# A change to a kernel

A Trainium2 kernel in Tile for eight cores. Each change is traced through the code before it is run; then its result is given, and at the end why.

## The inputs

From the reference program:

~~~python
kernel_name = 'mk_prb_d1_jaxref_r4_5be171'
~~~

The reference program's inputs, by name, type and shape, before any split over the cores:

~~~text
L0_attn_x: bfloat16 [8, 512, 256]
L0_attn_WQ: bfloat16 [256, 256]
L0_attn_WK: bfloat16 [256, 256]
L0_attn_WV: bfloat16 [256, 256]
L0_attn_WO: bfloat16 [256, 256]
L0_ffn_Wq: bfloat16 [16, 256, 64]
L0_ffn_Wk: bfloat16 [16, 256, 64]
L0_ffn_Wv: bfloat16 [16, 8, 256, 64]
L0_ffn_Wo: bfloat16 [16, 8, 64, 256]
L0_ffn_Wsel_v: bfloat16 [16, 8, 256]
L0_ffn_Wsel_o: bfloat16 [16, 8, 256]
L0_ffn_ln1_g: bfloat16 [256]
L0_ffn_ln1_b: bfloat16 [256]
L0_ffn_ln2_g: bfloat16 [256]
L0_ffn_ln2_b: bfloat16 [256]
L0_ffn_W1: bfloat16 [256, 1024]
L0_ffn_b1: bfloat16 [1024]
L0_ffn_W2: bfloat16 [1024, 256]
L0_ffn_b2: bfloat16 [256]
~~~

## The kernel

This version passes the check below.

~~~python
import numpy as np
import concourse.bass as bass
import concourse.tile as tile
from concourse import mybir
from concourse.masks import make_identity
FP32 = mybir.dt.float32
BF16 = mybir.dt.bfloat16
ACT = mybir.ActivationFunctionType
ALU = mybir.AluOpType
AX = mybir.AxisListType
SHIFT = 16.0
def input_shard_spec():
    return {"L0_attn_x": (("core_a", "core_b", "hbm"), None, None)}
def _rope_tables():
    half = 16
    inv = 10000.0 ** (-np.arange(half, dtype=np.float64) / half)
    ang = np.arange(512, dtype=np.float64)[None, :] * inv[:, None]
    cos = np.tile(np.cos(ang), (8, 1)).astype(np.float32)
    sin = np.tile(np.sin(ang), (8, 1)).astype(np.float32)
    return cos, sin
def kernel(tc, ins, outs):
    nc = tc.nc
    out = outs[0]
    x_d = ins["L0_attn_x"]
    cos_np, sin_np = _rope_tables()
    cos_d = nc.inline_tensor(cos_np, name="rope_cos")
    sin_d = nc.inline_tensor(sin_np, name="rope_sin")
    from contextlib import ExitStack
    with ExitStack() as es:
        def sb(name, bufs=1):
            return es.enter_context(tc.sbuf_pool(name=name, bufs=bufs))
        const = sb("const")
        wts = sb("wts")
        act = sb("act")
        wvp = sb("wvp", 6)
        wop = sb("wop", 3)
        gbp = sb("gbp", 4)
        work = sb("work", 2)
        ypool = sb("ypool", 2)
        vpool = sb("vpool", 5)
        ppool = sb("ppool", 2)
        small = sb("small", 4)
        dram = es.enter_context(tc.tile_pool(name="dram", bufs=1, space=bass.MemoryType.DRAM))
        early_es = ExitStack()
        early = early_es.enter_context(tc.sbuf_pool(name="early", bufs=1))
        early2 = early_es.enter_context(tc.sbuf_pool(name="early2", bufs=2))
        psA = es.enter_context(tc.psum_pool(name="psA", bufs=1))
        ps2 = es.enter_context(tc.psum_pool(name="ps2", bufs=2))
        def ld(out_, in_):
            return nc.sync.dma_start(out=out_, in_=in_)
        ident = const.tile([128, 128], BF16, name="ident")
        make_identity(nc, ident[:])
        ones = const.tile([128, 64], BF16, name="ones")
        nc.gpsimd.memset(ones[:], 1.0)
        tie = const.tile([128, 16, 8], FP32, name="tie")
        for e in range(8):
            nc.gpsimd.memset(tie[:, :, e], -1e-6 * e)
        epsb = const.tile([128, 1], FP32, name="epsb")
        nc.gpsimd.memset(epsb[:], 1e-5)
        shb = const.tile([128, 1], FP32, name="shb")
        nc.gpsimd.memset(shb[:], -SHIFT)
        nc.scalar.preload_act_table_set("natural_log_exp_and_others")
        xs = act.tile([128, 4, 256], BF16, name="xs")
        ld(xs[:], x_d[0].rearrange("(t p) d -> p t d", p=128))
        wsel = wts.tile([128, 2, 256], BF16, name="wsel")
        ld(wsel[:, 0, :], ins["L0_ffn_Wsel_v"].rearrange("h e d -> (h e) d"))
        ld(wsel[:, 1, :], ins["L0_ffn_Wsel_o"].rearrange("h e d -> (h e) d"))
        wk = early.tile([128, 16, 2, 64], BF16, name="wk")
        wq = early.tile([128, 16, 2, 64], BF16, name="wq")
        wqr = early.tile([128, 2, 4, 256], BF16, name="wqr")
        wkr = early.tile([128, 2, 4, 256], BF16, name="wkr")
        def load_qk_w(w_, n_):
            ld(w_[:].rearrange("a h j p -> a h (j p)"),
               ins[n_].rearrange("h (a j) p -> a h (j p)", j=2))
        def perm_qk_w(copy, wr, w_):
            for part in range(2):
                copy(wr[:, :, part, :].rearrange("a j (h i) -> a j h i", h=16),
                     w_[:, :, :, 16 * part:16 * part + 16].rearrange("a h j i -> a j h i"))
            copy(wr[:, :, 2:4, :].rearrange("a j c m -> a j (c m)").rearrange("a j (h i) -> a j h i", h=16),
                 w_[:, :, :, 32:64].rearrange("a h j i -> a j h i"))
        cos = const.tile([128, 512], BF16, name="cos")
        sin = const.tile([128, 512], BF16, name="sin")
        nc.gpsimd.dma_start(out=cos[:], in_=cos_d[:])
        nc.gpsimd.dma_start(out=sin[:], in_=sin_d[:])
        wv_t = {}
        def load_wv(h):
            t = wvp.tile([128, 8, 128], BF16, name="wv")
            ld(t[:], ins["L0_ffn_Wv"][h].rearrange("e (a j) p -> a e (j p)", j=2))
            wv_t[h] = t
        load_qk_w(wk, "L0_ffn_Wk")
        load_wv(0)
        load_wv(1)
        load_qk_w(wq, "L0_ffn_Wq")
        w1q = wts.tile([128, 2, 256], BF16, name="w1q")
        w1k = wts.tile([128, 2, 256], BF16, name="w1k")
        w1v = wts.tile([128, 2, 256], BF16, name="w1v")
        for w_, n_ in ((w1q, "L0_attn_WQ"), (w1k, "L0_attn_WK"), (w1v, "L0_attn_WV")):
            ld(w_[:], ins[n_].rearrange("(a j) c -> a j c", j=2))
        w1o = wts.tile([128, 4, 256], BF16, name="w1o")
        nc.gpsimd.memset(w1o[:], 0.0)
        wo_src = ins["L0_attn_WO"].rearrange("(g i r) c -> i r g c", g=4, i=4, r=16)
        for i in range(4):
            ld(w1o[32 * i:32 * i + 16, :, :], wo_src[i])
        w1qp = wts.tile([128, 2, 16, 32], BF16, name="w1qp")
        w1kp = wts.tile([128, 2, 16, 32], BF16, name="w1kp")
        for wp, w_ in ((w1qp, w1q), (w1kp, w1k)):
            nc.gpsimd.memset(wp[:], 0.0)
        load_wv(2)
        load_wv(3)
        V1 = act.tile([128, 4, 16, 32], BF16, name="V1")
        nc.gpsimd.memset(V1[:], 0.0)
        man = tc.manual_schedule(engines={mybir.EngineType.PE, mybir.EngineType.Activation, mybir.EngineType.DVE,
                                          mybir.EngineType.Pool})
        man.__enter__()
        def ln_stats(src_ap):
            st = small.tile([128, 6], FP32, name="bst")
            nc.vector.bn_stats(out=st[:], in_=src_ap)
            mv = small.tile([128, 2], FP32, name="bmv")
            nc.vector.bn_aggr(out=mv[:], in_=st[:])
            lg = small.tile([128, 1], FP32, name="blg")
            nc.scalar.activation(out=lg[:], in_=mv[:, 1:2], func=ACT.Ln, bias=epsb[:])
            rs = small.tile([128, 1], FP32, name="brs")
            nc.scalar.activation(out=rs[:], in_=lg[:], func=ACT.Exp, scale=-0.5)
            return mv, rs
        xn = act.tile([128, 4, 256], FP32, name="xn")
        xT = act.tile([128, 2, 512], BF16, name="xT")
        xTl = act.tile([128, 2, 512], BF16, name="xTl")
        wselT = wts.tile([128, 2, 256], BF16, name="wselT")
        pw = ps2.tile([128, 2, 256], BF16, name="Y")
        for g in range(2):
            for j in range(2):
                nc.tensor.transpose(pw[:, j, 128 * g:128 * g + 128], wsel[:, g, j::2], ident[:])
        nc.vector.tensor_copy(wselT[:], pw[:])
        for t in range(4):
            mv, rs = ln_stats(xs[:, t, :])
            nc.vector.tensor_scalar(out=xn[:, t, :], in0=xs[:, t, :], scalar1=mv[:, 0:1], scalar2=rs[:],
                                    op0=ALU.subtract, op1=ALU.mult)
            xhi = work.tile([128, 256], BF16, name="xhi")
            xlo = work.tile([128, 256], BF16, name="xlo")
            nc.vector.tensor_copy(xhi[:], xn[:, t, :])
            nc.vector.tensor_sub(xlo[:], xn[:, t, :], xhi[:])
            pt = ps2.tile([128, 2, 2, 128], BF16, name="S")
            for k, src in ((0, xhi), (1, xlo)):
                for j in range(2):
                    nc.tensor.transpose(pt[:, k, j, :], src[:, j::2], ident[:])
            nc.vector.tensor_copy(xT[:, :, 128 * t:128 * t + 128], pt[:, 0])
            nc.scalar.copy(xTl[:, :, 128 * t:128 * t + 128], pt[:, 1])
        gv = act.tile([128, 4, 128], FP32, name="gv")
        go = act.tile([128, 4, 128], BF16, name="go")
        logit = [act.tile([128, 4, 16, 8], FP32, name=f"logit{g}") for g in range(2)]
        def gate(g, dst):
            l4 = logit[g][:].rearrange("p t h e -> p (t h) e")
            lf = logit[g][:].rearrange("p t h e -> p (t h e)")
            m1 = early.tile([128, 64, 1], FP32, name="gm1")
            nc.vector.reduce_max(m1[:], l4, axis=AX.X)
            k1 = early.tile([128, 64, 8], FP32, name="gk1")
            nc.vector.tensor_tensor(k1[:], l4, m1[:].to_broadcast([128, 64, 8]), op=ALU.is_ge)
            nc.vector.scalar_tensor_tensor(k1[:], k1[:], -1e30, l4, op0=ALU.mult, op1=ALU.add)
            m2 = early.tile([128, 64, 1], FP32, name="gm2")
            nc.vector.reduce_max(m2[:], k1[:], axis=AX.X)
            k2 = early.tile([128, 64, 8], FP32, name="gk2")
            nc.vector.tensor_tensor(k2[:], l4, m2[:].to_broadcast([128, 64, 8]), op=ALU.is_ge)
            ex = early.tile([128, 512], FP32, name="gex")
            nc.scalar.activation(out=ex[:], in_=lf, func=ACT.Exp, scale=-1.0)
            nc.gpsimd.tensor_scalar(out=ex[:], in0=ex[:], scalar1=1e18, scalar2=None, op0=ALU.min)
            nc.scalar.activation(out=ex[:], in_=ex[:], func=ACT.Ln, bias=1.0)
            nc.scalar.activation(out=ex[:], in_=ex[:], func=ACT.Exp, scale=-1.0)
            nc.vector.tensor_mul(dst[:].rearrange("p t e -> p (t e)"), ex[:], k2[:].rearrange("p h e -> p (h e)"))
        for t in range(4):
            pl = ps2.tile([128, 2, 16, 8], FP32, name="S")
            ts = slice(128 * t, 128 * t + 128)
            n = 0
            for src in (xT, xTl):
                for j in range(2):
                    nc.tensor.matmul(pl[:].rearrange("p a h e -> p (a h e)"), src[:, j, ts], wselT[:, j, :],
                                     start=(n == 0), stop=(n == 3))
                    n += 1
            nc.vector.tensor_add(logit[0][:, t], pl[:, 0], tie[:])
            nc.vector.tensor_add(logit[1][:, t], pl[:, 1], tie[:])
        gate(0, gv)
        goT = act.tile([128, 512], BF16, name="goT")
        goT_d = dram.tile([128, 512], BF16, name="goT_d")
        def go_transpose():
            pg = ps2.tile([128, 512], BF16, name="S")
            for t in range(4):
                nc.tensor.transpose(pg[:, 128 * t:128 * t + 128], go[:, t, :], ident[:])
            nc.scalar.copy(goT[:], pg[:])
            ld(goT_d[:], goT[:])
        vts = {}
        ygs = {}
        def v_half(c, t, hh):
            if t == 0 and hh == 0:
                vts[c] = vpool.tile([128, 4, 2, 64], BF16, name="vt")
            vt = vts[c]
            ts = slice(128 * t, 128 * t + 128)
            if hh == 0:
                ygs[c] = ypool.tile([128, 2, 512], BF16, name="yg")
            yg = ygs[c]
            h = 2 * c + hh
            y = ps2.tile([128, 512], FP32, name="Y")
            for j in range(2):
                nc.tensor.matmul(y[:], xT[:, j, ts], wv_t[h][:, :, 64 * j:64 * j + 64],
                                 start=(j == 0), stop=(j == 1))
            nc.vector.tensor_tensor(
                yg[:, hh, :].rearrange("p (e q) -> p e q", e=8), y[:].rearrange("p (e q) -> p e q", e=8),
                gv[:, t, 8 * h:8 * h + 8].unsqueeze(2).to_broadcast([128, 8, 64]), op=ALU.mult)
            if hh == 1:
                a1 = ypool.tile([128, 2, 256], BF16, name="a1")
                nc.vector.tensor_add(a1[:], yg[:, :, 0:256], yg[:, :, 256:512])
                a2 = ypool.tile([128, 2, 128], BF16, name="a2")
                nc.vector.tensor_add(a2[:], a1[:, :, 0:128], a1[:, :, 128:256])
                nc.vector.tensor_add(vt[:, t], a2[:, :, 0:64], a2[:, :, 64:128])
        def v_unit(c, t):
            v_half(c, t, 0)
            v_half(c, t, 1)
        qk_d = [dram.tile([16, 64, 512], BF16, name=f"qk_d{i}") for i in range(2)]
        kq = act.tile([128, 16, 512], BF16, name="kq")
        kT = kq[:, 0:8, :]
        qT = kq[:, 8:16, :]
        flip = [0]
        def proj_bank():
            flip[0] = (flip[0] + 1) % 4
            if flip[0] < 2:
                return ps2.tile([128, 512], FP32, name="S")
            return psA.tile([128, 512], FP32, name="PV" if flip[0] == 2 else "SM")
        def proj(lhs, rhs, dst):
            pp = proj_bank()
            for j in range(2):
                nc.tensor.matmul(pp[:], lhs(j), rhs(j), start=(j == 0), stop=(j == 1))
            nc.scalar.copy(dst, pp[:])
        def rot(w_, a, part):
            e = early2.tile([128, 512], BF16, name=f"ro{part}")
            proj(lambda j: w_[:, j, part, 128 * a:128 * a + 128], lambda j: xT[:, j, :], e[:])
            return e
        def rope(qi, a, A, B):
            for eng, out_, ca, cb, op, r0 in ((nc.vector, "ra", cos, sin, "sub", 0), (nc.gpsimd, "rb", sin, cos, "add", 16)):
                r = early2.tile([128, 512], BF16, name=out_)
                t2 = early2.tile([128, 512], BF16, name="t" + out_)
                eng.tensor_mul(r[:], A[:], ca[:])
                eng.tensor_mul(t2[:], B[:], cb[:])
                (eng.tensor_sub if op == "sub" else eng.tensor_add)(r[:], r[:], t2[:])
                ld(qk_d[qi][8 * a:8 * a + 8, r0:r0 + 16, :], r[:])
        def pas(qi, w_, a2):
            e = early2.tile([128, 512], BF16, name="pas")
            proj(lambda j: w_[:, j, 2 + a2 // 2, 128 * (a2 % 2):128 * (a2 % 2) + 128], lambda j: xT[:, j, :], e[:])
            ld(qk_d[qi][4 * a2:4 * a2 + 4, 32:64, :], e[:])
        perm_qk_w(nc.scalar.copy, wkr, wk)
        perm_qk_w(nc.gpsimd.tensor_copy, wqr, wq)
        for wp, w_ in ((w1qp, w1q), (w1kp, w1k)):
            nc.gpsimd.tensor_copy(wp[:, :, :, 0:16], w_[:].rearrange("a j (h r) -> a j h r", h=16))
        vq = [(c, t) for c in range(3) for t in range(4)]
        def next_v():
            if vq:
                v_unit(*vq.pop(0))
        for a in range(2):
            for qi, w_, dstT in ((1, wkr, kT), (0, wqr, qT)):
                dv = qk_d[qi][:].rearrange("(c h) p s -> (h p) c s", h=2)
                A = rot(w_, a, 0)
                B = rot(w_, a, 1)
                next_v()
                pas(qi, w_, 2 * a)
                pas(qi, w_, 2 * a + 1)
                rope(qi, a, A, B)
                next_v()
                ld(dstT[:, 4 * a:4 * a + 4, :], dv[:, 4 * a:4 * a + 4, :])
        load_wv(4)
        load_wv(5)
        QT1 = act.tile([128, 4, 512], BF16, name="QT1")
        KT1 = act.tile([128, 4, 512], BF16, name="KT1")
        o1T = act.tile([128, 4, 512], BF16, name="o1T")
        gate(1, go)
        for g in range(4):
            for dst, wp in ((KT1, w1kp), (QT1, w1qp)):
                proj(lambda j: wp[:, j, 4 * g:4 * g + 4, :], lambda j: xT[:, j, :], dst[:, g, :])
            if g == 1:
                next_v()
        for t in range(4):
            pp = proj_bank()
            for j in range(2):
                nc.tensor.matmul(pp[:, 0:256], xT[:, j, 128 * t:128 * t + 128], w1v[:, j, :],
                                 start=(j == 0), stop=(j == 1))
            nc.scalar.copy(V1[:, t, :, 0:16], pp[:, 0:256].rearrange("p (h r) -> p h r", h=16))
        go_transpose()
        early_es.close()
        late = es.enter_context(tc.sbuf_pool(name="late", bufs=1, reuse_waits="tile"))
        ogpool = es.enter_context(tc.sbuf_pool(name="ogpool", bufs=4, reuse_waits="tile"))
        def softmax_norm(pv, sm, dst):
            L = work.tile([128, 512], FP32, name="L")
            nc.scalar.activation(out=L[:], in_=sm[:], func=ACT.Ln)
            nc.scalar.activation(out=L[:], in_=L[:], func=ACT.Exp, scale=-1.0)
            nc.vector.tensor_mul(dst, pv[:], L[:])
        Ps = {}
        def s_unit(c, t):
            if t == 0:
                Ps[c] = ppool.tile([128, 2, 4, 512], BF16, name="P", tag="P")
            P = Ps[c]
            ss = []
            for hh in range(2):
                s_ = ps2.tile([128, 512], FP32, name="S")
                nc.tensor.matmul(s_[:], kT[64 * hh:64 * hh + 64, c, 128 * t:128 * t + 128],
                                 qT[64 * hh:64 * hh + 64, c, :], start=True, stop=True)
                ss.append(s_)
            for hh in range(2):
                nc.scalar.activation(out=P[:, hh, t, :], in_=ss[hh][:], func=ACT.Exp, scale=0.125, bias=shb[:])
        oTs = {}
        def pv_unit(c):
            P, vt = Ps[c], vts[c]
            pv = psA.tile([128, 512], FP32, name="PV")
            sm = psA.tile([128, 512], FP32, name="SM")
            for t in range(4):
                for hh in range(2):
                    nc.tensor.matmul(sm[64 * hh:64 * hh + 64, :], ones[:], P[:, hh, t, :],
                                     start=(t == 0), stop=(t == 3))
            for t in range(4):
                for hh in range(2):
                    nc.tensor.matmul(pv[64 * hh:64 * hh + 64, :], vt[:, t, hh, :], P[:, hh, t, :],
                                     start=(t == 0), stop=(t == 3))
            oT = work.tile([128, 512], BF16, name="oT")
            softmax_norm(pv, sm, oT[:])
            oTs[c] = oT
        ogs = {}
        def og_unit(c, eh, es_):
            if (c, eh) not in ogs:
                ogs[c, eh] = ogpool.tile([128, 4, 512], BF16, name="og")
            og = ogs[c, eh]
            for e in es_:
                eng = nc.gpsimd if e >= (2 if c < 7 else 3) else nc.vector
                eng.tensor_mul(og[:, e, :], oTs[c][:], wos[c][1][eh][:, e, :])
        accs = []
        def o_unit(c, eh, ts_=range(4)):
            og, wo = ogs[c, eh], wos[c][0]
            if not accs:
                accs.extend(psA.tile([128, 2, 256], FP32, name=f"acc{i}") for i in range(2))
            for t in ts_:
                for e in range(4):
                    nc.tensor.matmul(accs[t // 2][:, t % 2, :], og[:, e, 128 * t:128 * t + 128],
                                     wo[:, 4 * eh + e, :],
                                     start=(c == 0 and eh == 0 and e == 0 and t % 2 == 0),
                                     stop=(c == 7 and eh == 1 and e == 3), skip_group_check=True)
        wos = {}
        def load_wo(c):
            wo = wop.tile([128, 8, 256], BF16, name="wo")
            for hh in range(2):
                ld(wo[64 * hh:64 * hh + 64], ins["L0_ffn_Wo"][2 * c + hh].rearrange("e p d -> p e d"))
            gbs = []
            for eh in range(2):
                gb = gbp.tile([128, 4, 512], BF16, name="gb")
                for hh in range(2):
                    h = 2 * c + hh
                    ld(gb[64 * hh:64 * hh + 64].rearrange("p e s -> p (e s)"),
                       goT_d[8 * h + 4 * eh:8 * h + 4 * eh + 4, :].rearrange("e s -> (e s)").unsqueeze(0)
                       .to_broadcast([64, 2048]))
                gbs.append(gb)
            wos[c] = (wo, gbs)
        P1s = {}
        def mha_s(g, t):
            n0 = 128 * t
            P1 = late.tile([128, 4, 512 - n0], BF16, name=f"P1{t}")
            P1s[g, t] = P1
            for i0 in (0, 2):
                ss = []
                for i in (i0, i0 + 1):
                    s_ = ps2.tile([128, 512], FP32, name="S")
                    nc.tensor.matmul(s_[:, n0:], KT1[32 * i:32 * i + 32, g, n0:n0 + 128],
                                     QT1[32 * i:32 * i + 32, g, n0:], start=True, stop=True)
                    ss.append(s_)
                for i in (i0, i0 + 1):
                    nc.scalar.activation(out=P1[:, i, :], in_=ss[i - i0][:, n0:], func=ACT.Exp, scale=0.25)
            nc.gpsimd.affine_select(out=P1[:, :, 0:128], in_=P1[:, :, 0:128],
                                    pattern=[[0, 4], [1, 128]], compare_op=ALU.is_ge, fill=0.0, base=0,
                                    channel_multiplier=-1)
        def mha_pv(g):
            pv = psA.tile([128, 512], FP32, name="PV")
            sm = psA.tile([128, 512], FP32, name="SM")
            for t in range(4):
                n0 = 128 * t
                for dst in (sm, pv):
                    for i in range(4):
                        lhs = ones[:, 0:32] if dst is sm else V1[:, t, 4 * g + i, :]
                        nc.tensor.matmul(dst[32 * i:32 * i + 32, n0:], lhs, P1s[g, t][:, i, :],
                                         start=(t == 0), stop=(t == 3), skip_group_check=True,
                                         tile_position=(0, 32 * i))
            softmax_norm(pv, sm, o1T[:, g, :])
        resb = act.tile([128, 4, 256], FP32, name="resb")
        lnb = {}
        for n_ in ("ln1_g", "ln1_b", "ln2_g", "ln2_b", "b2"):
            lnb[n_] = const.tile([128, 256], BF16, name=f"bc_{n_}")
        brow = const.tile([12, 128], BF16, name="brow")
        bcol = const.tile([128, 12], FP32, name="bcol")
        w1 = late.tile([128, 2, 1024], BF16, name="w1")
        w2 = late.tile([128, 8, 256], BF16, name="w2")
        def load_late():
            for n_, tb in lnb.items():
                ld(tb[:], ins["L0_ffn_" + n_][:].unsqueeze(0).to_broadcast([128, 256]))
            ld(w1[:], ins["L0_ffn_W1"].rearrange("(a j) f -> a j f", j=2))
            ld(w2[:], ins["L0_ffn_W2"].rearrange("(k a) d -> a k d", a=128))
            ld(brow[0:8, :], ins["L0_ffn_b1"].rearrange("(k a) -> k a", a=128))
            for n_, r0 in (("ln1_g", 8), ("ln1_b", 10)):
                src = ins["L0_ffn_" + n_].rearrange("(a j) -> j a", j=2)
                for j in range(2):
                    with nc.allow_non_contiguous_dma("tiny"):
                        ld(brow[r0 + j:r0 + j + 1, :], src[j:j + 1, :])
        def mha_out(t):
            pp = ps2.tile([128, 512], FP32, name="Y")
            for g in range(4):
                nc.tensor.matmul(pp[:, 0:256], o1T[:, g, 128 * t:128 * t + 128], w1o[:, g, :],
                                 start=(g == 0), stop=(g == 3))
            nc.vector.tensor_add(resb[:, t, :], pp[:, 0:256], xs[:, t, :])
            nc.gpsimd.tensor_add(resb[:, t, :], resb[:, t, :], lnb["ln2_b"][:])
        load_wo(0)
        for t in range(4):
            s_unit(0, t)
            next_v()
        load_wv(6)
        load_wv(7)
        load_late()
        mq = []
        for g in range(4):
            mq += [(mha_s, (g, t)) for t in range(4)] + [(mha_pv, (g,))]
        mq += [(mha_out, (t,)) for t in range(4)]
        def next_m():
            if mq:
                f, a_ = mq.pop(0)
                f(*a_)
        for c in range(8):
            if 0 < c and c + 3 < 8:
                load_wv(2 * c + 6)
                load_wv(2 * c + 7)
            if c < 7:
                load_wo(c + 1)
            pv_unit(c)
            for t in range(4):
                if c < 5:
                    v_half(c + 3, t, 0)
                if c > 0:
                    o_unit(c - 1, t // 2, [2 * (t % 2)])
                next_m()
                if c < 5:
                    v_half(c + 3, t, 1)
                if c > 0:
                    o_unit(c - 1, t // 2, [2 * (t % 2) + 1])
                if c < 7:
                    s_unit(c + 1, t)
                og_unit(c, t // 2, (2, 0) if t % 2 == 0 else (3, 1))
        pb = ps2.tile([128, 12], BF16, name="S")
        nc.tensor.transpose(pb[:], brow[:], ident[0:12, 0:12])
        nc.vector.tensor_copy(bcol[:], pb[:])
        srcb = act.tile([128, 4, 256], FP32, name="srcb")
        zT = act.tile([128, 2, 512], BF16, name="zT")
        hT = ppool.tile([128, 8, 512], BF16, name="hT", tag="P")
        yo = act.tile([128, 4, 256], BF16, name="yo")
        def ln1_unit(t):
            u = work.tile([128, 256], FP32, name="u")
            nc.vector.tensor_add(u[:], accs[t // 2][:, t % 2, :], xn[:, t, :])
            mv, rs = ln_stats(u[:])
            z = work.tile([128, 256], FP32, name="z")
            zb = work.tile([128, 256], BF16, name="zb")
            nc.vector.tensor_scalar(out=zb[:], in0=u[:], scalar1=mv[:, 0:1], scalar2=rs[:],
                                    op0=ALU.subtract, op1=ALU.mult)
            pt = ps2.tile([128, 2, 128], BF16, name="S")
            for j in range(2):
                nc.tensor.transpose(pt[:, j, :], zb[:, j::2], ident[:])
            for j in range(2):
                nc.scalar.activation(out=zT[:, j, 128 * t:128 * t + 128], in_=pt[:, j, :], func=ACT.Identity,
                                     scale=bcol[:, 8 + j:9 + j], bias=bcol[:, 10 + j:11 + j])
            nc.gpsimd.tensor_scalar(out=z[:], in0=u[:], scalar1=mv[:, 0:1], scalar2=rs[:],
                                    op0=ALU.subtract, op1=ALU.mult)
            nc.gpsimd.tensor_mul(z[:], z[:], lnb["ln1_g"][:])
            nc.gpsimd.tensor_add(z[:], z[:], lnb["ln1_b"][:])
            nc.gpsimd.tensor_add(srcb[:, t, :], z[:], lnb["b2"][:])
        def w1_unit(k, half):
            pp = ps2.tile([128, 512], FP32, name="Y")
            hs = slice(256 * half, 256 * half + 256)
            for j in range(2):
                nc.tensor.matmul(pp[:, 0:256], w1[:, j, 128 * k:128 * k + 128], zT[:, j, hs],
                                 start=(j == 0), stop=(j == 1))
            if k % 2 == 0:
                nc.scalar.activation(out=hT[:, k, hs], in_=pp[:, 0:256], func=ACT.Relu, bias=bcol[:, k:k + 1])
            else:
                nc.vector.tensor_scalar(out=hT[:, k, hs], in0=pp[:, 0:256], scalar1=bcol[:, k:k + 1], scalar2=0.0,
                                        op0=ALU.add, op1=ALU.max)
        def w2_unit(t):
            pp = ps2.tile([128, 512], FP32, name="S")
            for k in range(8):
                nc.tensor.matmul(pp[:, 0:256], hT[:, k, 128 * t:128 * t + 128], w2[:, k, :],
                                 start=(k == 0), stop=(k == 7))
            u = work.tile([128, 256], FP32, name="u")
            nc.vector.tensor_add(u[:], pp[:, 0:256], srcb[:, t, :])
            mv, rs = ln_stats(u[:])
            w = work.tile([128, 256], FP32, name="z")
            nc.vector.scalar_tensor_tensor(w[:], u[:], mv[:, 0:1], lnb["ln2_g"][:], op0=ALU.subtract, op1=ALU.mult)
            nc.vector.scalar_tensor_tensor(yo[:, t, :], w[:], rs[:], resb[:, t, :], op0=ALU.mult, op1=ALU.add)
        o_unit(7, 0)
        o_unit(7, 1, [0, 1])
        ln1_unit(0)
        ln1_unit(1)
        o_unit(7, 1, [2, 3])
        ln1_unit(2)
        ln1_unit(3)
        for half in range(2):
            for k in range(8):
                w1_unit(k, half)
            for t in (2 * half, 2 * half + 1):
                w2_unit(t)
        man.__exit__(None, None, None)
        every = kq[:].rearrange("p (r k) s -> p r (k s)", k=2)
        with tc.collective(replica_groups=[list(range(8))], shared_outs=[every], sems=1) as cc:
            (recv,) = cc.sems
            inc = cc.remote_dma_broadcast_einops(every, yo[:].rearrange("p t d -> p (t d)"), remote_sem=recv,
                                                 repeat="R p f -> S p R f")
            cc.wait_inc(recv, inc, acquire=[every])
        ev = every.rearrange("p r (t d) -> p r t d", t=4)
        for r in range(8):
            ld(out[r].rearrange("(t p) d -> p t d", p=128), ev[:, r])
~~~

## The check

Each version is built for the chip and then run in the instruction-level simulator with its race detector on. The run must end, and the outputs must be finite and agree with the reference within bounds. A version can fail by a data race, a semaphore race, a deadlock, NaN or inf, wrong values, a read of memory that it has not written, or a refusal by the build. The simulator fills memory that was never written with NaN and refuses most reads of bytes that still belong to an earlier tile. Tile gives a tile its slot at its first write; tiles of one tag take their slots in the order in which the code first writes them, while other ready work may be reordered; a deadlock over slots is found when the kernel is built. The race detector takes semaphore waits and drains, with what follows from them, as order. Queue order serves between TensorE's matmuls and transposes, except in the row-tile case below; on another engine it does not order a compute instruction's write after an earlier compute instruction's read, whatever the distance. It also counts as data races, when nothing orders them, two engines on one PSUM bank and 32-partition quadrant, reads included; two matmuls from different row tiles of one tiling mode into one bank and quadrant; and two Pool instructions in which different Q7 cores both read or both write the same 16 partitions, the cores being counted from each operand's start partition. A wait on an engine's compute instruction covers its earlier compute instructions. Most reads of SBUF or PSUM bytes last written under another tensor's name are refused, padding included.

## Change 1, to the kernel above

~~~diff
--- before.py
+++ after.py
@@ -112,15 +112,16 @@
         man = tc.manual_schedule(engines={mybir.EngineType.PE, mybir.EngineType.Activation, mybir.EngineType.DVE,
                                           mybir.EngineType.Pool})
         man.__enter__()
-        def ln_stats(src_ap):
-            st = small.tile([128, 6], FP32, name="bst")
-            nc.vector.bn_stats(out=st[:], in_=src_ap)
-            mv = small.tile([128, 2], FP32, name="bmv")
-            nc.vector.bn_aggr(out=mv[:], in_=st[:])
-            lg = small.tile([128, 1], FP32, name="blg")
-            nc.scalar.activation(out=lg[:], in_=mv[:, 1:2], func=ACT.Ln, bias=epsb[:])
-            rs = small.tile([128, 1], FP32, name="brs")
-            nc.scalar.activation(out=rs[:], in_=lg[:], func=ACT.Exp, scale=-0.5)
+        def ln_stats(src_aps):
+            n = len(src_aps)
+            mv = small.tile([128, n, 2], FP32, name="bmv")
+            for i, ap in enumerate(src_aps):
+                st = small.tile([128, 6], FP32, name="bst")
+                nc.vector.bn_stats(out=st[:], in_=ap)
+                nc.vector.bn_aggr(out=mv[:, i, :], in_=st[:])
+            rs = small.tile([128, n], FP32, name="brs")
+            nc.scalar.activation(out=rs[:], in_=mv[:, :, 1], func=ACT.Ln, bias=epsb[:])
+            nc.scalar.activation(out=rs[:], in_=rs[:], func=ACT.Exp, scale=-0.5)
             return mv, rs
         xn = act.tile([128, 4, 256], FP32, name="xn")
         xT = act.tile([128, 2, 512], BF16, name="xT")
@@ -130,29 +131,43 @@
         for g in range(2):
             for j in range(2):
                 nc.tensor.transpose(pw[:, j, 128 * g:128 * g + 128], wsel[:, g, j::2], ident[:])
-        nc.vector.tensor_copy(wselT[:], pw[:])
+        mv0, rs0 = ln_stats([xs[:, t, :] for t in range(4)])
+        xhis = []
+        xlos = []
         for t in range(4):
-            mv, rs = ln_stats(xs[:, t, :])
-            nc.vector.tensor_scalar(out=xn[:, t, :], in0=xs[:, t, :], scalar1=mv[:, 0:1], scalar2=rs[:],
+            nc.vector.tensor_scalar(out=xn[:, t, :], in0=xs[:, t, :], scalar1=mv0[:, t, 0:1], scalar2=rs0[:, t:t + 1],
                                     op0=ALU.subtract, op1=ALU.mult)
-            xhi = work.tile([128, 256], BF16, name="xhi")
-            xlo = work.tile([128, 256], BF16, name="xlo")
-            nc.vector.tensor_copy(xhi[:], xn[:, t, :])
-            nc.vector.tensor_sub(xlo[:], xn[:, t, :], xhi[:])
-            pt = ps2.tile([128, 2, 2, 128], BF16, name="S")
-            for k, src in ((0, xhi), (1, xlo)):
-                for j in range(2):
-                    nc.tensor.transpose(pt[:, k, j, :], src[:, j::2], ident[:])
-            nc.vector.tensor_copy(xT[:, :, 128 * t:128 * t + 128], pt[:, 0])
-            nc.scalar.copy(xTl[:, :, 128 * t:128 * t + 128], pt[:, 1])
+            xhi = early2.tile([128, 256], BF16, name="xhi")
+            nc.scalar.copy(xhi[:], xn[:, t, :])
+            xhis.append(xhi)
+            if t > 0:
+                xlo = early2.tile([128, 256], BF16, name="xlo")
+                nc.vector.tensor_sub(xlo[:], xn[:, t - 1, :], xhis[t - 1][:])
+                xlos.append(xlo)
+            if t == 3:
+                xlo = early2.tile([128, 256], BF16, name="xlo")
+                nc.vector.tensor_sub(xlo[:], xn[:, t, :], xhis[t][:])
+                xlos.append(xlo)
+            if t == 1:
+                nc.vector.tensor_copy(wselT[:], pw[:])
+            for tt in ([t - 1] if t > 0 else []) + ([3] if t == 3 else []):
+                pt = ps2.tile([128, 2, 2, 128], BF16, name="S")
+                for k, src in ((0, xhis[tt]), (1, xlos[tt])):
+                    for j in range(2):
+                        nc.tensor.transpose(pt[:, k, j, :], src[:, j::2], ident[:])
+                nc.vector.tensor_copy(xT[:, :, 128 * tt:128 * tt + 128], pt[:, 0])
+                nc.scalar.copy(xTl[:, :, 128 * tt:128 * tt + 128], pt[:, 1])
         gv = act.tile([128, 4, 128], FP32, name="gv")
         go = act.tile([128, 4, 128], BF16, name="go")
         logit = [act.tile([128, 4, 16, 8], FP32, name=f"logit{g}") for g in range(2)]
         def gate(g, dst):
             l4 = logit[g][:].rearrange("p t h e -> p (t h) e")
             lf = logit[g][:].rearrange("p t h e -> p (t h e)")
+            ex = early.tile([128, 512], FP32, name="gex")
+            nc.scalar.activation(out=ex[:], in_=lf, func=ACT.Exp, scale=-1.0)
             m1 = early.tile([128, 64, 1], FP32, name="gm1")
             nc.vector.reduce_max(m1[:], l4, axis=AX.X)
+            nc.vector.tensor_scalar(out=ex[:], in0=ex[:], scalar1=1e18, scalar2=None, op0=ALU.min)
             k1 = early.tile([128, 64, 8], FP32, name="gk1")
             nc.vector.tensor_tensor(k1[:], l4, m1[:].to_broadcast([128, 64, 8]), op=ALU.is_ge)
             nc.vector.scalar_tensor_tensor(k1[:], k1[:], -1e30, l4, op0=ALU.mult, op1=ALU.add)
@@ -160,9 +175,6 @@
             nc.vector.reduce_max(m2[:], k1[:], axis=AX.X)
             k2 = early.tile([128, 64, 8], FP32, name="gk2")
             nc.vector.tensor_tensor(k2[:], l4, m2[:].to_broadcast([128, 64, 8]), op=ALU.is_ge)
-            ex = early.tile([128, 512], FP32, name="gex")
-            nc.scalar.activation(out=ex[:], in_=lf, func=ACT.Exp, scale=-1.0)
-            nc.gpsimd.tensor_scalar(out=ex[:], in0=ex[:], scalar1=1e18, scalar2=None, op0=ALU.min)
             nc.scalar.activation(out=ex[:], in_=ex[:], func=ACT.Ln, bias=1.0)
             nc.scalar.activation(out=ex[:], in_=ex[:], func=ACT.Exp, scale=-1.0)
             nc.vector.tensor_mul(dst[:].rearrange("p t e -> p (t e)"), ex[:], k2[:].rearrange("p h e -> p (h e)"))
@@ -176,8 +188,8 @@
                                      start=(n == 0), stop=(n == 3))
                     n += 1
             nc.vector.tensor_add(logit[0][:, t], pl[:, 0], tie[:])
-            nc.vector.tensor_add(logit[1][:, t], pl[:, 1], tie[:])
-        gate(0, gv)
+            nc.scalar.copy(logit[1][:, t], pl[:, 1])
+            nc.gpsimd.tensor_add(logit[1][:, t], logit[1][:, t], tie[:])
         goT = act.tile([128, 512], BF16, name="goT")
         goT_d = dram.tile([128, 512], BF16, name="goT_d")
         def go_transpose():
@@ -248,6 +260,7 @@
         perm_qk_w(nc.gpsimd.tensor_copy, wqr, wq)
         for wp, w_ in ((w1qp, w1q), (w1kp, w1k)):
             nc.gpsimd.tensor_copy(wp[:, :, :, 0:16], w_[:].rearrange("a j (h r) -> a j h r", h=16))
+        gate(0, gv)
         vq = [(c, t) for c in range(3) for t in range(4)]
         def next_v():
             if vq:
@@ -257,11 +270,13 @@
                 dv = qk_d[qi][:].rearrange("(c h) p s -> (h p) c s", h=2)
                 A = rot(w_, a, 0)
                 B = rot(w_, a, 1)
-                next_v()
+                if (a, qi) != (0, 1):
+                    next_v()
                 pas(qi, w_, 2 * a)
                 pas(qi, w_, 2 * a + 1)
+                if (a, qi) != (0, 1):
+                    next_v()
                 rope(qi, a, A, B)
-                next_v()
                 ld(dstT[:, 4 * a:4 * a + 4, :], dv[:, 4 * a:4 * a + 4, :])
         load_wv(4)
         load_wv(5)
@@ -307,14 +322,15 @@
             P, vt = Ps[c], vts[c]
             pv = psA.tile([128, 512], FP32, name="PV")
             sm = psA.tile([128, 512], FP32, name="SM")
-            for t in range(4):
-                for hh in range(2):
-                    nc.tensor.matmul(sm[64 * hh:64 * hh + 64, :], ones[:], P[:, hh, t, :],
-                                     start=(t == 0), stop=(t == 3))
-            for t in range(4):
-                for hh in range(2):
-                    nc.tensor.matmul(pv[64 * hh:64 * hh + 64, :], vt[:, t, hh, :], P[:, hh, t, :],
-                                     start=(t == 0), stop=(t == 3))
+            for ts_ in ((0, 1, 2), (3,)):
+                for t in ts_:
+                    for hh in range(2):
+                        nc.tensor.matmul(sm[64 * hh:64 * hh + 64, :], ones[:], P[:, hh, t, :],
+                                         start=(t == 0), stop=(t == 3))
+                for t in ts_:
+                    for hh in range(2):
+                        nc.tensor.matmul(pv[64 * hh:64 * hh + 64, :], vt[:, t, hh, :], P[:, hh, t, :],
+                                         start=(t == 0), stop=(t == 3))
             oT = work.tile([128, 512], BF16, name="oT")
             softmax_norm(pv, sm, oT[:])
             oTs[c] = oT
@@ -353,22 +369,27 @@
                 gbs.append(gb)
             wos[c] = (wo, gbs)
         P1s = {}
-        def mha_s(g, t):
+        def mha_s(g, t, part=0):
             n0 = 128 * t
-            P1 = late.tile([128, 4, 512 - n0], BF16, name=f"P1{t}")
-            P1s[g, t] = P1
-            for i0 in (0, 2):
-                ss = []
-                for i in (i0, i0 + 1):
-                    s_ = ps2.tile([128, 512], FP32, name="S")
-                    nc.tensor.matmul(s_[:, n0:], KT1[32 * i:32 * i + 32, g, n0:n0 + 128],
-                                     QT1[32 * i:32 * i + 32, g, n0:], start=True, stop=True)
-                    ss.append(s_)
-                for i in (i0, i0 + 1):
-                    nc.scalar.activation(out=P1[:, i, :], in_=ss[i - i0][:, n0:], func=ACT.Exp, scale=0.25)
-            nc.gpsimd.affine_select(out=P1[:, :, 0:128], in_=P1[:, :, 0:128],
-                                    pattern=[[0, 4], [1, 128]], compare_op=ALU.is_ge, fill=0.0, base=0,
-                                    channel_multiplier=-1)
+            n = 512 - n0
+            if part == 0:
+                P1s[g, t] = late.tile([128, 4, n], BF16, name=f"P1{t}")
+            P1 = P1s[g, t]
+            ss = [ps2.tile([128, 512], FP32, name="S") for _ in range(2)]
+            groups = [[2 * part, 2 * part + 1]] if t < 2 else [[0, 1], [2, 3]]
+            for k, grp in enumerate(groups):
+                for i in grp:
+                    nc.tensor.matmul(ss[i % 2][:, k * n:k * n + n], KT1[32 * i:32 * i + 32, g, n0:n0 + 128],
+                                     QT1[32 * i:32 * i + 32, g, n0:], start=True, stop=True, skip_group_check=True)
+            for b_ in range(2):
+                heads = slice(2 * part + b_, 2 * part + b_ + 1) if t < 2 else slice(b_, 4, 2)
+                k = len(groups)
+                nc.scalar.activation(out=P1[:, heads, :], in_=ss[b_][:, 0:k * n].rearrange("p (k n) -> p k n", k=k),
+                                     func=ACT.Exp, scale=0.25)
+            if part == 1 or t >= 2:
+                nc.gpsimd.affine_select(out=P1[:, :, 0:128], in_=P1[:, :, 0:128],
+                                        pattern=[[0, 4], [1, 128]], compare_op=ALU.is_ge, fill=0.0, base=0,
+                                        channel_multiplier=-1)
         def mha_pv(g):
             pv = psA.tile([128, 512], FP32, name="PV")
             sm = psA.tile([128, 512], FP32, name="SM")
@@ -416,7 +437,7 @@
         load_late()
         mq = []
         for g in range(4):
-            mq += [(mha_s, (g, t)) for t in range(4)] + [(mha_pv, (g,))]
+            mq += [(mha_s, a_) for a_ in ((g, 0, 0), (g, 0, 1), (g, 1, 0), (g, 1, 1), (g, 2), (g, 3))] + [(mha_pv, (g,))]
         mq += [(mha_out, (t,)) for t in range(4)]
         def next_m():
             if mq:
@@ -445,31 +466,42 @@
         pb = ps2.tile([128, 12], BF16, name="S")
         nc.tensor.transpose(pb[:], brow[:], ident[0:12, 0:12])
         nc.vector.tensor_copy(bcol[:], pb[:])
+        b12 = const.tile([128, 256], FP32, name="b12")
+        nc.gpsimd.tensor_add(b12[:], lnb["ln1_b"][:], lnb["b2"][:])
         srcb = act.tile([128, 4, 256], FP32, name="srcb")
         zT = act.tile([128, 2, 512], BF16, name="zT")
         hT = ppool.tile([128, 8, 512], BF16, name="hT", tag="P")
         yo = act.tile([128, 4, 256], BF16, name="yo")
-        def ln1_unit(t):
-            u = work.tile([128, 256], FP32, name="u")
-            nc.vector.tensor_add(u[:], accs[t // 2][:, t % 2, :], xn[:, t, :])
-            mv, rs = ln_stats(u[:])
-            z = work.tile([128, 256], FP32, name="z")
-            zb = work.tile([128, 256], BF16, name="zb")
-            nc.vector.tensor_scalar(out=zb[:], in0=u[:], scalar1=mv[:, 0:1], scalar2=rs[:],
-                                    op0=ALU.subtract, op1=ALU.mult)
-            pt = ps2.tile([128, 2, 128], BF16, name="S")
-            for j in range(2):
-                nc.tensor.transpose(pt[:, j, :], zb[:, j::2], ident[:])
-            for j in range(2):
-                nc.scalar.activation(out=zT[:, j, 128 * t:128 * t + 128], in_=pt[:, j, :], func=ACT.Identity,
-                                     scale=bcol[:, 8 + j:9 + j], bias=bcol[:, 10 + j:11 + j])
-            nc.gpsimd.tensor_scalar(out=z[:], in0=u[:], scalar1=mv[:, 0:1], scalar2=rs[:],
-                                    op0=ALU.subtract, op1=ALU.mult)
-            nc.gpsimd.tensor_mul(z[:], z[:], lnb["ln1_g"][:])
-            nc.gpsimd.tensor_add(z[:], z[:], lnb["ln1_b"][:])
-            nc.gpsimd.tensor_add(srcb[:, t, :], z[:], lnb["b2"][:])
+        def ln1_pair(half):
+            tt = (2 * half, 2 * half + 1)
+            us = []
+            for t in tt:
+                u = work.tile([128, 256], FP32, name="u")
+                nc.vector.tensor_add(u[:], accs[half][:, t % 2, :], xn[:, t, :])
+                us.append(u)
+            mv, rs = ln_stats([u[:] for u in us])
+            zbs = []
+            for i, t in enumerate(tt):
+                zb = work.tile([128, 256], BF16, name="zb")
+                nc.vector.tensor_scalar(out=zb[:], in0=us[i][:], scalar1=mv[:, i, 0:1], scalar2=rs[:, i:i + 1],
+                                        op0=ALU.subtract, op1=ALU.mult)
+                zbs.append(zb)
+            for i, t in enumerate(tt):
+                pt = ps2.tile([128, 2, 128], BF16, name="S")
+                for j in range(2):
+                    nc.tensor.transpose(pt[:, j, :], zbs[i][:, j::2], ident[:])
+                for j in range(2):
+                    nc.scalar.activation(out=zT[:, j, 128 * t:128 * t + 128], in_=pt[:, j, :], func=ACT.Identity,
+                                         scale=bcol[:, 8 + j:9 + j], bias=bcol[:, 10 + j:11 + j])
+            for i, t in enumerate(tt):
+                z = work.tile([128, 256], FP32, name="z")
+                nc.gpsimd.tensor_scalar(out=z[:], in0=us[i][:], scalar1=mv[:, i, 0:1], scalar2=rs[:, i:i + 1],
+                                        op0=ALU.subtract, op1=ALU.mult)
+                nc.gpsimd.tensor_mul(z[:], z[:], lnb["ln1_g"][:])
+                nc.gpsimd.tensor_add(srcb[:, t, :], z[:], b12[:])
         def w1_unit(k, half):
-            pp = ps2.tile([128, 512], FP32, name="Y")
+            pp = (ps2.tile([128, 512], FP32, name="Y") if k % 4 < 2 else
+                  psA.tile([128, 512], FP32, name="PV" if k % 4 == 2 else "SM"))
             hs = slice(256 * half, 256 * half + 256)
             for j in range(2):
                 nc.tensor.matmul(pp[:, 0:256], w1[:, j, 128 * k:128 * k + 128], zT[:, j, hs],
@@ -479,29 +511,36 @@
             else:
                 nc.vector.tensor_scalar(out=hT[:, k, hs], in0=pp[:, 0:256], scalar1=bcol[:, k:k + 1], scalar2=0.0,
                                         op0=ALU.add, op1=ALU.max)
-        def w2_unit(t):
-            pp = ps2.tile([128, 512], FP32, name="S")
-            for k in range(8):
-                nc.tensor.matmul(pp[:, 0:256], hT[:, k, 128 * t:128 * t + 128], w2[:, k, :],
-                                 start=(k == 0), stop=(k == 7))
-            u = work.tile([128, 256], FP32, name="u")
-            nc.vector.tensor_add(u[:], pp[:, 0:256], srcb[:, t, :])
-            mv, rs = ln_stats(u[:])
-            w = work.tile([128, 256], FP32, name="z")
-            nc.vector.scalar_tensor_tensor(w[:], u[:], mv[:, 0:1], lnb["ln2_g"][:], op0=ALU.subtract, op1=ALU.mult)
-            nc.vector.scalar_tensor_tensor(yo[:, t, :], w[:], rs[:], resb[:, t, :], op0=ALU.mult, op1=ALU.add)
+        def w2_pair(half):
+            tt = (2 * half, 2 * half + 1)
+            us = []
+            for t in tt:
+                pp = ps2.tile([128, 512], FP32, name="S")
+                for k in range(8):
+                    nc.tensor.matmul(pp[:, 0:256], hT[:, k, 128 * t:128 * t + 128], w2[:, k, :],
+                                     start=(k == 0), stop=(k == 7))
+                u = work.tile([128, 256], FP32, name="u")
+                nc.vector.tensor_add(u[:], pp[:, 0:256], srcb[:, t, :])
+                us.append(u)
+            mv, rs = ln_stats([u[:] for u in us])
+            ws_ = []
+            for i, t in enumerate(tt):
+                w = work.tile([128, 256], FP32, name="z")
+                nc.vector.scalar_tensor_tensor(w[:], us[i][:], mv[:, i, 0:1], lnb["ln2_g"][:], op0=ALU.subtract, op1=ALU.mult)
+                ws_.append(w)
+            for i, t in enumerate(tt):
+                nc.vector.scalar_tensor_tensor(yo[:, t, :], ws_[i][:], rs[:, i:i + 1], resb[:, t, :], op0=ALU.mult, op1=ALU.add)
         o_unit(7, 0)
         o_unit(7, 1, [0, 1])
-        ln1_unit(0)
-        ln1_unit(1)
+        ln1_pair(0)
         o_unit(7, 1, [2, 3])
-        ln1_unit(2)
-        ln1_unit(3)
-        for half in range(2):
-            for k in range(8):
-                w1_unit(k, half)
-            for t in (2 * half, 2 * half + 1):
-                w2_unit(t)
+        for k in range(8):
+            w1_unit(k, 0)
+        ln1_pair(1)
+        w2_pair(0)
+        for k in range(8):
+            w1_unit(k, 1)
+        w2_pair(1)
         man.__exit__(None, None, None)
         every = kq[:].rearrange("p (r k) s -> p r (k s)", k=2)
         with tc.collective(replica_groups=[list(range(8))], shared_outs=[every], sems=1) as cc:
~~~

### Trace

1. The hunks in order:
   - `ln_stats` takes a list. `bmv` becomes [128, n, 2], `brs` becomes [128, n], and Exp runs in place.
   - The LN prologue batches four tiles. `xhi`/`xlo` move to `early2` (2 slots), and the `wselT` copy moves to trip t=1.
   - `gate`: `gex` is written earlier, and the min moves to DVE.
   - `logit[1]` is made by an ACT copy plus a Pool add, and `gate(0, gv)` moves down.
   - Projection loop: `next_v()` is skipped for (a, qi) = (0, 1).
   - `pv_unit`: the t order is split (0,1,2),(3).
   - `mha_s`: gains `part`. Two "S" banks hold four heads for t >= 2, and `mq` has more entries.
   - Tail: `b12`, `ln1_pair`, `w2_pair`, and `w1_unit` banks Y/PV/SM.

2. `ln_stats`. Can a reader of `mv` or `rs` see unwritten columns? With n=4, bn_aggr writes `mv[:, i, :]` for i=0..3 before Ln reads `mv[:, :, 1]`, a [128,4] strided read. Ln writes all of `rs`, and Exp reads and writes the same tile on ACT, a dependency tracked on that tile. `bst` rotates 4 slots, each read at once by its bn_aggr. Every column is filled before use.

3. Prologue slots.
   - `xhi`: trip 0 writes xhi0 and trip 1 writes xhi1. Trip 2 writes xhi2 into xhi0's slot, whose readers are the sub and transposes of trip 1. Trip 3 writes xhi3 into xhi1's slot, read in trip 2.
   - `xlo`: xlo0 comes in trip 1, xlo1 in trip 2, xlo2 and xlo3 in trip 3. xlo3 needs xlo1's slot, which the transposes of trip 2 released.
   - `pt` on "S": tt=0 in trip 1, 1 in trip 2, 2 and 3 in trip 3. Each reuse waits on copies issued in an earlier trip or just before.
   - No engine waits on something later in its own queue. `wselT` is written before the logit matmuls, so no cycle forms here.

4. Logits. DVE reads `pl[:, 0]` and ACT reads `pl[:, 1]`, one bank. Could that collide? Both are accesses of one PSUM tile from different engines, which get an ordering dependency by bank. The ACT copy writes SBUF `logit[1]`, and Pool adds `tie` in place in SBUF only, so Pool is legal. `gate(1, go)` comes long after.

5. `gate`. ACT writes ex, DVE clips it, then ACT applies Ln and Exp. The clip still precedes Ln. `gate(0, gv)` now stands before the first `next_v`, so `gv` is written before `v_half` reads it.

6. `next_v` count. `vq` holds 3 × 4 = 12 entries.
   - Before: 4 loop trips × 2 = 8, plus 1 at `if g == 1`, plus 4 beside `s_unit(0, t)`, giving 13.
   - After: the trip a=0, qi=1 loses both, so 6 + 1 + 4 = 11.
   - By hand: the loop pops (0,0)..(1,1), g==1 pops (1,2), and the four s_unit trips pop (1,3),(2,0),(2,1),(2,2). Entry (2,3) stays.
   - Does any later line run it? The main loop calls `v_half(c + 3, ...)` with c+3 from 3 to 7, never 2.
   - So `vts[2][:, 3]` is never written, and `pv_unit(2)` reads `vt[:, t, hh, :]` at t=3. `vpool` has 5 buffers and `vts[2]` is its third tile, so the slot has no earlier contents. This is a certain read of unwritten bytes at c=2.

7. `pv_unit`. In `sm` and `pv`, start falls at t=0 and stop at t=3 within each column half. They are separate banks, so the split interleave does not cut either accumulation. hh selects output partitions 0–63 or 64–127, different quadrants with full-height rows.

8. `mha_s`, t=0, part 0: `groups` = [[0,1]], n=512. Head 0 goes to ss[0] columns 0–511 and head 1 to ss[1]. These are two banks, one matmul each. Part 1 takes new "S" tiles for heads 2 and 3. The reuse waits on the ACT reads of the former tiles.

9. `mha_s`, t=2: n0=256, n=256, `groups` = [[0,1],[2,3]].
   - k=0: i=0 writes ss[0][:, 0:256] from KT1 partitions 0–31; i=1 writes ss[1][:, 0:256] from partitions 32–63.
   - k=1: i=2 writes ss[0][:, 256:512] from partitions 64–95; i=3 writes ss[1][:, 256:512] from partitions 96–127.
   - Two heads share a bank: i=0 in row tile 0 and i=2 in row tile 64, both K=32, M=128, all four output quadrants.
   - At t=3, n=128 and the same pairs use columns 0–127 and 128–255.

10. Does anything order i=0 against i=2? Both are TensorE instructions on the same tile, and nothing reads `ss` between them; the ACT Exp comes after all four. The intervening i=1 is another row tile and gives no wait. The Trainium skill's PSUM page states that different row tiles may not access one bank at the same time, that software must synchronise them, and that two such writes into one bank × quadrant raise the collision. Queue order alone does not serve across row tiles of one tiling mode that write one bank × quadrant, so the disjoint columns do not help. The old code gave every head its own "S" tile, so two live heads never shared a bank. This pair is an unordered bank conflict on every schedule.

11. When is each fault met? The new `mq` has 4 × 7 + 4 = 32 entries against 32 `next_m` calls, so nothing is dropped there. c=0 runs (0,0,0),(0,0,1),(0,1,0),(0,1,1), and c=1, t=0 runs `mha_s(0, 2)`. `pv_unit(2)` opens c=2, later on the PE queue. The bank conflict therefore comes first.

12. Tail.
    - `b12` is added from `lnb` tiles loaded earlier.
    - `ln1_pair` uses two `u`, two `zb` and two `z` slots, each rotated after earlier readers. `ln1_pair(1)` waits on Pool's reads of pair 0, which need nothing later.
    - `w1_unit(k, 0)` reads zT columns 0–255, written by pair 0. Its PV and SM banks were last read by `softmax_norm`.
    - `w2_pair(0)` reads hT columns 0–255, complete by then. No cycle appears.

13. Weighing: two faults hold on every schedule. The first met is the row-tile conflict in `mha_s` for t >= 2, at c=1. The missing (2,3) unit would give a read of unwritten memory, or NaN, at c=2. The forecast is a data race, with the unwritten read as the alternative if the detector reports later.

Verdict before the run: it fails with a data race (chance of passing: 2 in 100).

### Result

The version failed with a data race.

~~~text
concourse.bass_interp.WorkerRaceCondition: Worker process crashed during simulation: 1 (exit code 1), 2 (exit code 1), 3 (exit code 1), 4 (exit code 1), 5 (exit code 1), 6 (exit code 1), 7 (exit code 1), 8 (exit code 1)
Worker 1 raised bass_rust.PsumBankConflict: PSUM bank conflict (core 0): PE WRITE(S_986) and the earlier PE WRITE(S_986) both use PSUM bank 7, partitions 0-31, and nothing orders them: the earlier instruction is PE instruction #438 and engine PE is only synchronized with PE instructions through #392. PSUM collision: two Tensor Engine matmuls from different row tiles (stationary operands at SBUF partitions 0 and 64, tiling mode 32x128) write the same PSUM bank quadrant (partitions 0-127 and 0-127) without ordering. The PE array runs different row tiles of one tiling mode concurrently; on trn2 t [cut]
Prior Instruction I-988 :  PE Matmult out=[dt.float32@S_986_set:[[512, 128], [1, 256]]] in=[dt.bfloat16@QT1_573_set+256:[[2048, 32], [1, 256]], dt.bfloat16@KT1_574_set+256:[[2048, 32], [1, 128]]] start_tensor_calc=True stop_tensor_calc=True tile_size=(32, 128) tile_position=(0, 0) ldweights=False  layer=timed_kernel
Current Instruction I-990 :  PE Matmult out=[dt.float32@S_986_set+256:[[512, 128], [1, 256]]] in=[dt.bfloat16@QT1_573_set+131328:[[2048, 32], [1, 256]], dt.bfloat16@KT1_574_set+131328:[[2048, 32], [1, 128]]] start_tensor_calc=True stop_tensor_calc=True tile_size=(32, 128) tile_position=(64, 0) ldweights=False  update:S[PE_88]+=7 layer=timed_kernel
Prior Instruction Traceback:
File "kernel.py", line 458, in kernel
next_m()
File "kernel.py", line 445, in next_m
f(*a_)
File "kernel.py", line 382, in mha_s
nc.tensor.matmul(ss[i % 2][:, k * n:k * n + n], KT1[32 * i:32 * i + 32, g, n0:n0 + 128],
~~~

## Trying a fix

Steps 9 and 10 found it: I-988 is head 0 at tile_position (0, 0), I-990 head 2 at (64, 0), both writing S_986 in bank 7 at `t=2`. Synchronization reaches only #392, before #438. Step 6's missing `(2, 3)` unit needs repair too.

~~~diff
--- before.py
+++ after.py
@@ -288,5 +288,5 @@
             for dst, wp in ((KT1, w1kp), (QT1, w1qp)):
                 proj(lambda j: wp[:, j, 4 * g:4 * g + 4, :], lambda j: xT[:, j, :], dst[:, g, :])
-            if g == 1:
+            if g % 2 == 1:
                 next_v()
         for t in range(4):
@@ -376,15 +376,11 @@
                 P1s[g, t] = late.tile([128, 4, n], BF16, name=f"P1{t}")
             P1 = P1s[g, t]
-            ss = [ps2.tile([128, 512], FP32, name="S") for _ in range(2)]
-            groups = [[2 * part, 2 * part + 1]] if t < 2 else [[0, 1], [2, 3]]
-            for k, grp in enumerate(groups):
-                for i in grp:
-                    nc.tensor.matmul(ss[i % 2][:, k * n:k * n + n], KT1[32 * i:32 * i + 32, g, n0:n0 + 128],
-                                     QT1[32 * i:32 * i + 32, g, n0:], start=True, stop=True, skip_group_check=True)
-            for b_ in range(2):
-                heads = slice(2 * part + b_, 2 * part + b_ + 1) if t < 2 else slice(b_, 4, 2)
-                k = len(groups)
-                nc.scalar.activation(out=P1[:, heads, :], in_=ss[b_][:, 0:k * n].rearrange("p (k n) -> p k n", k=k),
-                                     func=ACT.Exp, scale=0.25)
+            for i0 in ((2 * part,) if t < 2 else (0, 2)):
+                ss = [ps2.tile([128, 512], FP32, name="S") for _ in range(2)]
+                for i in (i0, i0 + 1):
+                    nc.tensor.matmul(ss[i - i0][:, 0:n], KT1[32 * i:32 * i + 32, g, n0:n0 + 128],
+                                     QT1[32 * i:32 * i + 32, g, n0:], start=True, stop=True)
+                for i in (i0, i0 + 1):
+                    nc.scalar.activation(out=P1[:, i, :], in_=ss[i - i0][:, 0:n], func=ACT.Exp, scale=0.25)
             if part == 1 or t >= 2:
                 nc.gpsimd.affine_select(out=P1[:, :, 0:128], in_=P1[:, :, 0:128],
~~~

Each live head now has its own "S" tile, and heads 2 and 3 reuse the slots only after the ACT reads of heads 0 and 1. The `mq` count stays 32. The extra `next_v()` at `g=3` gives 6 + 2 + 4 = 12 units, after `load_wv(5)`, so `vts[2]` is filled. No new buffers are added. The main risk is a tail fault that the early stop concealed; the traced tail dependencies make that unlikely. Chance of passing: 88 in 100.

The patched version passed the check.

The run confirms the check passes with both hunks together; neither was tested alone, and the patched version was not run on a chip. The patch cures the bank conflict: each head has its own "S" tile, and reuse waits for the ACT reads. The `next_v()` at `g=3` mends the missing unit. Given up for `t >= 2` are the two-head banks and the Exp calls over two heads; the split into parts for `t < 2` and the longer `mq`, 32 entries against 24 before the change, remain.

## Why change 1 failed

The deciding rule is on the Trainium skill's PSUM page: different row tiles must not write one bank at the same time, and software must order them. Before the change each head had its own `s_`, whose slot was reused only after its Exp read. The second fault's rule: every entry of `vq` must be popped before its `vt` is read.

A chip would be harmed by the conflict: that page reports error 1004, or silently wrong sums for narrow writes.

The trace in hindsight. The forecast was right. Step 10 decided it, with step 9's bank layout.

Step 6's count holds as well, and the patched version makes 12 calls for 12 entries. That the failing version would have read unwritten `vts[2]` bytes was not shown by a run, since the conflict stopped it first. Step 11's order, conflict at c=1 before `pv_unit(2)`, fits the message, whose pair has 256 columns, so t=2.

Step 12 is too broad on the PV and SM banks: `softmax_norm` is their last reader only before `k` = 2 and 3 of the first half. Each later `w1_unit` on such a bank follows the read by the `w1_unit` that used it before, and waits for that read. The verdict does not depend on this.

To carry over. When a change packs several K=32 matmuls into one PSUM tile, list the stationary operand's start partition and the output quadrants for each writer of the bank; different row tiles of one tiling mode that write the same quadrant need an ordering wait, an explicit drain or separate banks, even for disjoint columns. When calls that drain a work list are dropped, recount calls against entries.
